# A change to a kernel

A Trainium2 kernel in Tile for eight cores. Each change is traced through the code before it is run; then its result is given, and at the end why.

## The inputs

From the reference program:

~~~python
kernel_name = 'mk_xattn_ffn_d1_seqx_r4_6b7252'
~~~

The reference program's inputs, by name, type and shape, before any split over the cores:

~~~text
x: bfloat16 [2, 512, 1024]
ctx_4096: bfloat16 [2, 1024, 1024]
L0_xattn_x1_scale: bfloat16 [1]
L0_xattn_x1_zp: bfloat16 [1]
L0_xattn_x2_scale: bfloat16 [1]
L0_xattn_x2_zp: bfloat16 [1]
L0_ffn_gate_w: bfloat16 [8, 1024]
L0_ffn_base_w: bfloat16 [1024, 1024]
L0_ffn_base_b: bfloat16 [1024]
L0_ffn_lora_A: bfloat16 [8, 16, 1024]
L0_ffn_lora_B: bfloat16 [8, 1024, 16]
~~~

## The kernel

This version passes the check below.

~~~python
from concourse import bass, mybir
from concourse.masks import make_identity
F32 = mybir.dt.float32
BF16 = mybir.dt.bfloat16
F16 = mybir.dt.float16
ALU = mybir.AluOpType
AF = mybir.ActivationFunctionType
P = 128
D = 1024
KT = 8
E = 8
R = 16
EPS = 1e-5
OFF = 1024.0
def input_shard_spec():
    return {
        "x": ("core_a", ("core_b", "hbm"), None),
        "ctx_4096": ("core_a", None, None),
    }
def kernel(tc, ins, outs):
    nc = tc.nc
    out = outs[0][:, :, :].flatten_outer_dims()
    x = ins["x"][:, :, :].flatten_outer_dims()
    ctx = ins["ctx_4096"][:, :, :].flatten_outer_dims()
    W, Bv = ins["L0_ffn_base_w"][:, :], ins["L0_ffn_base_b"]
    A = ins["L0_ffn_lora_A"][:, :, :].flatten_outer_dims()
    LB, G = ins["L0_ffn_lora_B"], ins["L0_ffn_gate_w"]
    sc = [ins[f"L0_xattn_{n}"] for n in ("x1_scale", "x1_zp", "x2_scale", "x2_zp")]
    with (
        tc.sbuf_pool(name="const", bufs=1) as cp,
        tc.sbuf_pool(name="work", bufs=1) as wp,
        tc.sbuf_pool(name="rot", bufs=3) as rp,
        tc.psum_pool(name="pst", bufs=3) as pst,
        tc.psum_pool(name="psm", bufs=1) as psm,
    ):
        scal = cp.tile([P, 4], BF16, name="scal")
        for i in range(4):
            nc.gpsimd.dma_start(scal[:, i : i + 1], sc[i][:].rearrange("(a b) -> a b", b=1).broadcast_to([P, 1]))
        xt = wp.tile([P, D], BF16, name="xt")
        nc.sync.dma_start(xt[:], x)
        ctxt = [wp.tile([P, D], BF16, name=f"ctx{k}") for k in range(KT)]
        wt = [wp.tile([P, D], BF16, name=f"w{k}") for k in range(KT)]
        for k in range(KT):
            (nc.sync if k % 2 else nc.scalar).dma_start(ctxt[k][:], ctx[k * P : (k + 1) * P, :])
        at = wp.tile([P, D], BF16, name="at")
        nc.sync.dma_start(at[:], A)
        gt = wp.tile([E, D], BF16, name="gt")
        nc.sync.dma_start(gt[:], G[:, :])
        bvt = wp.tile([1, D], BF16, name="bvt")
        nc.sync.dma_start(bvt[:], Bv[:].rearrange("(a b) -> a b", a=1))
        lbt = wp.tile([P, E, 8, R], BF16, name="lbt")
        nc.sync.dma_start(lbt[:], LB[:, :, :].rearrange("e (p j) r -> p e j r", j=8))
        for k in range(KT):
            (nc.sync if k % 2 else nc.scalar).dma_start(wt[k][:], W[k * P : (k + 1) * P, :])
        idh = cp.tile([P, P], F16, name="idh")
        make_identity(nc, idh[:])
        idb = cp.tile([P, P], BF16, name="idb")
        nc.vector.tensor_copy(idb[:], idh[:])
        onesc = cp.tile([P, 1], F16, name="onesc")
        nc.vector.memset(onesc[:], 1.0)
        onesr = cp.tile([1, P], BF16, name="onesr")
        nc.vector.memset(onesr[:], 1.0)
        epst = cp.tile([P, 1], F32, name="epst")
        nc.vector.memset(epst[:], EPS)
        sf = cp.tile([P, 4], F32, name="sf")
        nc.vector.tensor_copy(sf[:], scal[:])
        rs = cp.tile([P, 4], F32, name="rs")
        nc.vector.reciprocal(rs[:], sf[:])
        zo = cp.tile([P, 4], F32, name="zo")
        nc.vector.tensor_scalar(zo[:], sf[:], OFF, None, op0=ALU.add)
        cs = cp.tile([P, 1], F32, name="cs")
        nc.vector.tensor_mul(cs[:], sf[:, 0:1], sf[:, 2:3])
        rs1, z1o, rs2, z2o = rs[:, 0:1], zo[:, 1:2], rs[:, 2:3], zo[:, 3:4]
        def ln_scale(src, nm):
            st = cp.tile([P, 2, 6], F32, name=f"st{nm}")
            for h in range(2):
                nc.vector.bn_stats(st[:, h, :], src[:, h * 512 : (h + 1) * 512])
            mv = cp.tile([P, 2], F32, name=f"mv{nm}")
            nc.vector.bn_aggr(mv[:], st[:])
            sd = cp.tile([P, 1], F32, name=f"sd{nm}")
            nc.scalar.activation(sd[:], mv[:, 1:2], AF.Sqrt, bias=epst[:])
            rstd = cp.tile([P, 1], F32, name=f"rstd{nm}")
            nc.vector.reciprocal(rstd[:], sd[:])
            return mv[:, 0:1], rstd
        m1, rstd1 = ln_scale(xt, "1")
        a1 = cp.tile([P, 1], F32, name="a1")
        nc.vector.tensor_mul(a1[:], rstd1[:], rs1)
        b1 = cp.tile([P, 1], F32, name="b1")
        nc.vector.tensor_mul(b1[:], m1, a1[:])
        nc.vector.tensor_sub(b1[:], z1o, b1[:])
        q1 = wp.tile([P, D], F16, name="q1")
        nc.vector.tensor_scalar(q1[:], xt[:], a1[:], b1[:], op0=ALU.mult, op1=ALU.add)
        nc.vector.tensor_scalar(q1[:], q1[:], OFF, OFF + 255.0, op0=ALU.max, op1=ALU.min)
        q1T = wp.tile([P, KT, P], F16, name="q1T")
        tp = pst.tile([P, KT, P], F16, name="tp")
        for k in range(KT):
            nc.tensor.transpose(tp[:, k, :], q1[:, k * P : (k + 1) * P], idh[:])
        nc.vector.tensor_scalar(q1T[:], tp[:], z1o, None, op0=ALU.subtract)
        rsum = psm.tile([P, 1], F32, name="rsum")
        for k in range(KT):
            nc.tensor.matmul(rsum[:], q1T[:, k, :], onesc[:], start=k == 0, stop=k == KT - 1)
        corr = cp.tile([P, 1], F32, name="corr")
        nc.vector.tensor_mul(corr[:], z2o, cs[:])
        nc.vector.tensor_mul(corr[:], rsum[:], corr[:])
        xc = wp.tile([P, D], F32, name="xc")
        nc.vector.tensor_scalar(xc[:], xt[:], corr[:], None, op0=ALU.subtract)
        y = [psm.tile([P, 512], F32, name=f"y{h}") for h in range(2)]
        for k in range(KT):
            q2 = rp.tile([P, D], F16, name="q2")
            nc.vector.tensor_scalar(q2[:], ctxt[k][:], rs2, z2o, op0=ALU.mult, op1=ALU.add)
            nc.vector.tensor_scalar(q2[:], q2[:], OFF, OFF + 255.0, op0=ALU.max, op1=ALU.min)
            for h in range(2):
                nc.tensor.matmul(y[h][:], q1T[:, k, :], q2[:, h * 512 : (h + 1) * 512], start=k == 0, stop=k == KT - 1)
        WT = wp.tile([P, KT, D], BF16, name="WT")
        AT = wp.tile([P, KT, P + E], BF16, name="AT")
        BT = wp.tile([P, D], BF16, name="BT")
        tp = pst.tile([P, KT, P], BF16, name="tp")
        for k in range(KT):
            nc.tensor.transpose(tp[:, k, :], at[:, k * P : (k + 1) * P], idb[:])
        nc.scalar.copy(AT[:, :, 0:P], tp[:])
        tp = pst.tile([P, KT, P], BF16, name="tp")
        for k in range(KT):
            nc.tensor.transpose(tp[:, k, 0:E], gt[:, k * P : (k + 1) * P], idb[0:E, 0:E])
        nc.scalar.copy(AT[:, :, P:], tp[:, :, 0:E])
        tp = pst.tile([P, KT, P], BF16, name="tp")
        lb2 = wp.tile([P, 8, E, R], BF16, name="lb2")
        nc.gpsimd.tensor_copy(lb2[:].rearrange("p j e r -> p e j r"), lbt[:])
        for j in range(8):
            nc.tensor.transpose(tp[:, j, :], lb2[:, j].rearrange("p e r -> p (e r)"), idb[:])
        nc.scalar.copy(BT[:].rearrange("q (p j) -> q j p", j=8), tp[:])
        for o in range(KT):
            tp = pst.tile([P, KT, P], BF16, name="tp")
            for k in range(KT):
                nc.tensor.transpose(tp[:, k, :], wt[o][:, k * P : (k + 1) * P], idb[:])
            nc.scalar.copy(WT[:, :, o * P : (o + 1) * P], tp[:])
        bb = wp.tile([P, D], F32, name="bb")
        for h in range(2):
            z = psm.tile([P, 512], F32, name="z")
            nc.tensor.matmul(z[:], onesr[:], bvt[:, h * 512 : (h + 1) * 512], start=True, stop=True)
            nc.scalar.copy(bb[:, h * 512 : (h + 1) * 512], z[:])
        x2 = wp.tile([P, D], F32, name="x2")
        for h in range(2):
            s = slice(h * 512, (h + 1) * 512)
            nc.vector.scalar_tensor_tensor(x2[:, s], y[h][:], cs[:], xc[:, s], op0=ALU.mult, op1=ALU.add)
        m2, rstd2 = ln_scale(x2, "2")
        xn = wp.tile([P, D], BF16, name="xn")
        nc.vector.tensor_scalar(xn[:], x2[:], m2, rstd2[:], op0=ALU.subtract, op1=ALU.mult)
        nc.gpsimd.tensor_add(bb[:], bb[:], x2[:])
        xnT = wp.tile([P, KT, P], BF16, name="xnT")
        tp = pst.tile([P, KT, P], BF16, name="tp")
        for k in range(KT):
            nc.tensor.transpose(tp[:, k, :], xn[:, k * P : (k + 1) * P], idb[:])
        nc.vector.tensor_copy(xnT[:], tp[:])
        lg = psm.tile([P, P + E], F32, name="rsum")
        for k in range(KT):
            nc.tensor.matmul(lg[:], xnT[:, k, :], AT[:, k, :], start=k == 0, stop=k == KT - 1)
        o = [psm.tile([P, 512], F32, name=f"y{h}") for h in range(2)]
        for h in range(2):
            for k in range(KT):
                nc.tensor.matmul(o[h][:], xnT[:, k, :], WT[:, k, h * 512 : (h + 1) * 512], start=k == 0, stop=False)
        lgs = cp.tile([P, E], F32, name="lgs")
        nc.vector.tensor_copy(lgs[:], lg[:, P:])
        top = cp.tile([P, 8], F32, name="top")
        nc.vector.max(top[:], lgs[:])
        nm = cp.tile([P, 1], F32, name="nm")
        nc.vector.tensor_scalar(nm[:], top[:, 0:1], -1.0, None, op0=ALU.mult)
        ex = cp.tile([P, E], F32, name="ex")
        nc.scalar.activation(ex[:], lgs[:], AF.Exp, bias=nm[:])
        nc.vector.scalar_tensor_tensor(ex[:], lgs[:], top[:, 1:2], ex[:], op0=ALU.is_ge, op1=ALU.mult)
        den = cp.tile([P, 1], F32, name="den")
        nc.vector.tensor_reduce(den[:], ex[:], axis=mybir.AxisListType.X, op=ALU.add)
        nc.vector.reciprocal(den[:], den[:])
        nc.vector.tensor_scalar(ex[:], ex[:], den[:], 2.0, op0=ALU.mult, op1=ALU.mult)
        wl = cp.tile([P, E, R], BF16, name="wl")
        nc.vector.tensor_mul(wl[:], lg[:, 0:P].rearrange("p (e r) -> p e r", r=R), ex[:].unsqueeze(2).broadcast_to([P, E, R]))
        tpl = pst.tile([P, KT, P], BF16, name="tp")
        nc.tensor.transpose(tpl[:, 0, :], wl[:].rearrange("p e r -> p (e r)"), idb[:])
        wlT = cp.tile([P, P], BF16, name="wlT")
        nc.vector.tensor_copy(wlT[:], tpl[:, 0, :])
        mine = wp.tile([P, D], BF16, name="mine")
        for h in range(2):
            s = slice(h * 512, (h + 1) * 512)
            nc.tensor.matmul(o[h][:], wlT[:], BT[:, s], start=False, stop=True)
            nc.vector.tensor_add(mine[:, s], o[h][:], bb[:, s])
        every = wp.tile([P, 8, D], BF16, name="every")
        with tc.collective(replica_groups=[list(range(8))], shared_outs=[every[:]], sems=1) as cc:
            (recv,) = cc.sems
            cc.remote_dma_broadcast_einops(every[:], mine[:], remote_sem=recv, repeat="R p f -> S p R f")
            cc.wait_inc(recv, 16, acquire=[every[:]])
        nc.sync.dma_start(out.rearrange("(r p) f -> p r f", r=8), in_=every[:])
~~~

## The check

Each version is built for the chip and then run in the instruction-level simulator with its race detector on. The run must end, and the outputs must be finite and agree with the reference within bounds. A version can fail by a data race, a semaphore race, a deadlock, NaN or inf, wrong values, a read of memory that it has not written, or a refusal by the build. The simulator fills memory that was never written with NaN and refuses most reads of bytes that still belong to an earlier tile. Tile gives a tile its slot at its first write; tiles of one tag take their slots in the order in which the code first writes them, while other ready work may be reordered; a deadlock over slots is found when the kernel is built.

## Change 1, to the kernel above

~~~diff
--- before.py
+++ after.py
@@ -1,190 +1,320 @@
 from concourse import bass, mybir
+from concourse.libnrt import PhysicalAddress, get_dma_mask_from_physical, logical_to_physical_core_id
 from concourse.masks import make_identity
 F32 = mybir.dt.float32
 BF16 = mybir.dt.bfloat16
 F16 = mybir.dt.float16
 ALU = mybir.AluOpType
 AF = mybir.ActivationFunctionType
+ET = mybir.EngineType
 P = 128
 D = 1024
-KT = 8
 E = 8
 R = 16
 EPS = 1e-5
 OFF = 1024.0
+HALF = 512
 def input_shard_spec():
     return {
         "x": ("core_a", ("core_b", "hbm"), None),
         "ctx_4096": ("core_a", None, None),
     }
+def _phys(logical, arm):
+    return logical_to_physical_core_id(logical % 128, arm.node_id_4, trn_type="TRN2")
 def kernel(tc, ins, outs):
     nc = tc.nc
     out = outs[0][:, :, :].flatten_outer_dims()
     x = ins["x"][:, :, :].flatten_outer_dims()
     ctx = ins["ctx_4096"][:, :, :].flatten_outer_dims()
-    W, Bv = ins["L0_ffn_base_w"][:, :], ins["L0_ffn_base_b"]
+    W = ins["L0_ffn_base_w"][:, :]
+    Bv = ins["L0_ffn_base_b"]
     A = ins["L0_ffn_lora_A"][:, :, :].flatten_outer_dims()
-    LB, G = ins["L0_ffn_lora_B"], ins["L0_ffn_gate_w"]
+    LB, G = ins["L0_ffn_lora_B"][:, :, :], ins["L0_ffn_gate_w"][:, :]
     sc = [ins[f"L0_xattn_{n}"] for n in ("x1_scale", "x1_zp", "x2_scale", "x2_zp")]
+    v, s, g, pe, sy = nc.vector, nc.scalar, nc.gpsimd, nc.tensor, nc.sync
     with (
         tc.sbuf_pool(name="const", bufs=1) as cp,
         tc.sbuf_pool(name="work", bufs=1) as wp,
-        tc.sbuf_pool(name="rot", bufs=3) as rp,
         tc.psum_pool(name="pst", bufs=3) as pst,
         tc.psum_pool(name="psm", bufs=1) as psm,
     ):
-        scal = cp.tile([P, 4], BF16, name="scal")
-        for i in range(4):
-            nc.gpsimd.dma_start(scal[:, i : i + 1], sc[i][:].rearrange("(a b) -> a b", b=1).broadcast_to([P, 1]))
-        xt = wp.tile([P, D], BF16, name="xt")
-        nc.sync.dma_start(xt[:], x)
-        ctxt = [wp.tile([P, D], BF16, name=f"ctx{k}") for k in range(KT)]
-        wt = [wp.tile([P, D], BF16, name=f"w{k}") for k in range(KT)]
-        for k in range(KT):
-            (nc.sync if k % 2 else nc.scalar).dma_start(ctxt[k][:], ctx[k * P : (k + 1) * P, :])
-        at = wp.tile([P, D], BF16, name="at")
-        nc.sync.dma_start(at[:], A)
-        gt = wp.tile([E, D], BF16, name="gt")
-        nc.sync.dma_start(gt[:], G[:, :])
-        bvt = wp.tile([1, D], BF16, name="bvt")
-        nc.sync.dma_start(bvt[:], Bv[:].rearrange("(a b) -> a b", a=1))
-        lbt = wp.tile([P, E, 8, R], BF16, name="lbt")
-        nc.sync.dma_start(lbt[:], LB[:, :, :].rearrange("e (p j) r -> p e j r", j=8))
-        for k in range(KT):
-            (nc.sync if k % 2 else nc.scalar).dma_start(wt[k][:], W[k * P : (k + 1) * P, :])
-        idh = cp.tile([P, P], F16, name="idh")
-        make_identity(nc, idh[:])
-        idb = cp.tile([P, P], BF16, name="idb")
-        nc.vector.tensor_copy(idb[:], idh[:])
-        onesc = cp.tile([P, 1], F16, name="onesc")
-        nc.vector.memset(onesc[:], 1.0)
-        onesr = cp.tile([1, P], BF16, name="onesr")
-        nc.vector.memset(onesr[:], 1.0)
-        epst = cp.tile([P, 1], F32, name="epst")
-        nc.vector.memset(epst[:], EPS)
-        sf = cp.tile([P, 4], F32, name="sf")
-        nc.vector.tensor_copy(sf[:], scal[:])
-        rs = cp.tile([P, 4], F32, name="rs")
-        nc.vector.reciprocal(rs[:], sf[:])
-        zo = cp.tile([P, 4], F32, name="zo")
-        nc.vector.tensor_scalar(zo[:], sf[:], OFF, None, op0=ALU.add)
-        cs = cp.tile([P, 1], F32, name="cs")
-        nc.vector.tensor_mul(cs[:], sf[:, 0:1], sf[:, 2:3])
-        rs1, z1o, rs2, z2o = rs[:, 0:1], zo[:, 1:2], rs[:, 2:3], zo[:, 3:4]
-        def ln_scale(src, nm):
-            st = cp.tile([P, 2, 6], F32, name=f"st{nm}")
-            for h in range(2):
-                nc.vector.bn_stats(st[:, h, :], src[:, h * 512 : (h + 1) * 512])
-            mv = cp.tile([P, 2], F32, name=f"mv{nm}")
-            nc.vector.bn_aggr(mv[:], st[:])
-            sd = cp.tile([P, 1], F32, name=f"sd{nm}")
-            nc.scalar.activation(sd[:], mv[:, 1:2], AF.Sqrt, bias=epst[:])
-            rstd = cp.tile([P, 1], F32, name=f"rstd{nm}")
-            nc.vector.reciprocal(rstd[:], sd[:])
-            return mv[:, 0:1], rstd
-        m1, rstd1 = ln_scale(xt, "1")
-        a1 = cp.tile([P, 1], F32, name="a1")
-        nc.vector.tensor_mul(a1[:], rstd1[:], rs1)
-        b1 = cp.tile([P, 1], F32, name="b1")
-        nc.vector.tensor_mul(b1[:], m1, a1[:])
-        nc.vector.tensor_sub(b1[:], z1o, b1[:])
-        q1 = wp.tile([P, D], F16, name="q1")
-        nc.vector.tensor_scalar(q1[:], xt[:], a1[:], b1[:], op0=ALU.mult, op1=ALU.add)
-        nc.vector.tensor_scalar(q1[:], q1[:], OFF, OFF + 255.0, op0=ALU.max, op1=ALU.min)
-        q1T = wp.tile([P, KT, P], F16, name="q1T")
-        tp = pst.tile([P, KT, P], F16, name="tp")
-        for k in range(KT):
-            nc.tensor.transpose(tp[:, k, :], q1[:, k * P : (k + 1) * P], idh[:])
-        nc.vector.tensor_scalar(q1T[:], tp[:], z1o, None, op0=ALU.subtract)
-        rsum = psm.tile([P, 1], F32, name="rsum")
-        for k in range(KT):
-            nc.tensor.matmul(rsum[:], q1T[:, k, :], onesc[:], start=k == 0, stop=k == KT - 1)
-        corr = cp.tile([P, 1], F32, name="corr")
-        nc.vector.tensor_mul(corr[:], z2o, cs[:])
-        nc.vector.tensor_mul(corr[:], rsum[:], corr[:])
-        xc = wp.tile([P, D], F32, name="xc")
-        nc.vector.tensor_scalar(xc[:], xt[:], corr[:], None, op0=ALU.subtract)
-        y = [psm.tile([P, 512], F32, name=f"y{h}") for h in range(2)]
-        for k in range(KT):
-            q2 = rp.tile([P, D], F16, name="q2")
-            nc.vector.tensor_scalar(q2[:], ctxt[k][:], rs2, z2o, op0=ALU.mult, op1=ALU.add)
-            nc.vector.tensor_scalar(q2[:], q2[:], OFF, OFF + 255.0, op0=ALU.max, op1=ALU.min)
-            for h in range(2):
-                nc.tensor.matmul(y[h][:], q1T[:, k, :], q2[:, h * 512 : (h + 1) * 512], start=k == 0, stop=k == KT - 1)
-        WT = wp.tile([P, KT, D], BF16, name="WT")
-        AT = wp.tile([P, KT, P + E], BF16, name="AT")
-        BT = wp.tile([P, D], BF16, name="BT")
-        tp = pst.tile([P, KT, P], BF16, name="tp")
-        for k in range(KT):
-            nc.tensor.transpose(tp[:, k, :], at[:, k * P : (k + 1) * P], idb[:])
-        nc.scalar.copy(AT[:, :, 0:P], tp[:])
-        tp = pst.tile([P, KT, P], BF16, name="tp")
-        for k in range(KT):
-            nc.tensor.transpose(tp[:, k, 0:E], gt[:, k * P : (k + 1) * P], idb[0:E, 0:E])
-        nc.scalar.copy(AT[:, :, P:], tp[:, :, 0:E])
-        tp = pst.tile([P, KT, P], BF16, name="tp")
-        lb2 = wp.tile([P, 8, E, R], BF16, name="lb2")
-        nc.gpsimd.tensor_copy(lb2[:].rearrange("p j e r -> p e j r"), lbt[:])
-        for j in range(8):
-            nc.tensor.transpose(tp[:, j, :], lb2[:, j].rearrange("p e r -> p (e r)"), idb[:])
-        nc.scalar.copy(BT[:].rearrange("q (p j) -> q j p", j=8), tp[:])
-        for o in range(KT):
-            tp = pst.tile([P, KT, P], BF16, name="tp")
-            for k in range(KT):
-                nc.tensor.transpose(tp[:, k, :], wt[o][:, k * P : (k + 1) * P], idb[:])
-            nc.scalar.copy(WT[:, :, o * P : (o + 1) * P], tp[:])
-        bb = wp.tile([P, D], F32, name="bb")
-        for h in range(2):
-            z = psm.tile([P, 512], F32, name="z")
-            nc.tensor.matmul(z[:], onesr[:], bvt[:, h * 512 : (h + 1) * 512], start=True, stop=True)
-            nc.scalar.copy(bb[:, h * 512 : (h + 1) * 512], z[:])
-        x2 = wp.tile([P, D], F32, name="x2")
-        for h in range(2):
-            s = slice(h * 512, (h + 1) * 512)
-            nc.vector.scalar_tensor_tensor(x2[:, s], y[h][:], cs[:], xc[:, s], op0=ALU.mult, op1=ALU.add)
-        m2, rstd2 = ln_scale(x2, "2")
-        xn = wp.tile([P, D], BF16, name="xn")
-        nc.vector.tensor_scalar(xn[:], x2[:], m2, rstd2[:], op0=ALU.subtract, op1=ALU.mult)
-        nc.gpsimd.tensor_add(bb[:], bb[:], x2[:])
-        xnT = wp.tile([P, KT, P], BF16, name="xnT")
-        tp = pst.tile([P, KT, P], BF16, name="tp")
-        for k in range(KT):
-            nc.tensor.transpose(tp[:, k, :], xn[:, k * P : (k + 1) * P], idb[:])
-        nc.vector.tensor_copy(xnT[:], tp[:])
-        lg = psm.tile([P, P + E], F32, name="rsum")
-        for k in range(KT):
-            nc.tensor.matmul(lg[:], xnT[:, k, :], AT[:, k, :], start=k == 0, stop=k == KT - 1)
-        o = [psm.tile([P, 512], F32, name=f"y{h}") for h in range(2)]
-        for h in range(2):
-            for k in range(KT):
-                nc.tensor.matmul(o[h][:], xnT[:, k, :], WT[:, k, h * 512 : (h + 1) * 512], start=k == 0, stop=False)
-        lgs = cp.tile([P, E], F32, name="lgs")
-        nc.vector.tensor_copy(lgs[:], lg[:, P:])
-        top = cp.tile([P, 8], F32, name="top")
-        nc.vector.max(top[:], lgs[:])
-        nm = cp.tile([P, 1], F32, name="nm")
-        nc.vector.tensor_scalar(nm[:], top[:, 0:1], -1.0, None, op0=ALU.mult)
-        ex = cp.tile([P, E], F32, name="ex")
-        nc.scalar.activation(ex[:], lgs[:], AF.Exp, bias=nm[:])
-        nc.vector.scalar_tensor_tensor(ex[:], lgs[:], top[:, 1:2], ex[:], op0=ALU.is_ge, op1=ALU.mult)
-        den = cp.tile([P, 1], F32, name="den")
-        nc.vector.tensor_reduce(den[:], ex[:], axis=mybir.AxisListType.X, op=ALU.add)
-        nc.vector.reciprocal(den[:], den[:])
-        nc.vector.tensor_scalar(ex[:], ex[:], den[:], 2.0, op0=ALU.mult, op1=ALU.mult)
-        wl = cp.tile([P, E, R], BF16, name="wl")
-        nc.vector.tensor_mul(wl[:], lg[:, 0:P].rearrange("p (e r) -> p e r", r=R), ex[:].unsqueeze(2).broadcast_to([P, E, R]))
-        tpl = pst.tile([P, KT, P], BF16, name="tp")
-        nc.tensor.transpose(tpl[:, 0, :], wl[:].rearrange("p e r -> p (e r)"), idb[:])
-        wlT = cp.tile([P, P], BF16, name="wlT")
-        nc.vector.tensor_copy(wlT[:], tpl[:, 0, :])
-        mine = wp.tile([P, D], BF16, name="mine")
-        for h in range(2):
-            s = slice(h * 512, (h + 1) * 512)
-            nc.tensor.matmul(o[h][:], wlT[:], BT[:, s], start=False, stop=True)
-            nc.vector.tensor_add(mine[:, s], o[h][:], bb[:, s])
-        every = wp.tile([P, 8, D], BF16, name="every")
-        with tc.collective(replica_groups=[list(range(8))], shared_outs=[every[:]], sems=1) as cc:
-            (recv,) = cc.sems
-            cc.remote_dma_broadcast_einops(every[:], mine[:], remote_sem=recv, repeat="R p f -> S p R f")
-            cc.wait_inc(recv, 16, acquire=[every[:]])
-        nc.sync.dma_start(out.rearrange("(r p) f -> p r f", r=8), in_=every[:])
+        def col(nm, n=1, dt=F32):
+            return cp.tile([P, n], dt, name=nm)
+        ev = [wp.tile([P, 8, 512], BF16, name=f"ev{h}") for h in range(2)]
+        res = [wp.tile([P, 8, 512], BF16, name=f"res{h}") for h in range(2)]
+        mine = [wp.tile([P, 512], BF16, name=f"mine{h}") for h in range(2)]
+        with (
+            tc.manual_schedule(),
+            tc.collective(
+                replica_groups=[list(range(8))],
+                shared_outs=[ev[0][:], ev[1][:], res[0][:], res[1][:]],
+                sems=6,
+            ) as cc,
+        ):
+            scal = col("scal", 4, BF16)
+            xt = wp.tile([P, D], BF16, name="xt")
+            cv = ctx.rearrange("(h p j) n -> p h j n", h=2, j=4)
+            ct = [wp.tile([P, 2, D], BF16, name=f"ct{c}") for c in range(4)]
+            wsh = wp.tile([P, D], BF16, name="wsh")
+            at = wp.tile([P, D], BF16, name="at")
+            gt = wp.tile([E, D], BF16, name="gt")
+            bvt = wp.tile([1, D], BF16, name="bvt")
+            lbt = wp.tile([64, E, 256], BF16, name="lbt")
+            def load_ctx(c):
+                sy.dma_start(ct[c][:], cv[:, c // 2, (c % 2) * 2 : (c % 2) * 2 + 2, :])
+            for h in range(2):
+                sy.dma_start(xt[:, h * HALF : (h + 1) * HALF], x[:, h * HALF : (h + 1) * HALF])
+            load_ctx(0)
+            for i in range(4):
+                sy.dma_start(scal[:, i : i + 1], sc[i][:].rearrange("(a b) -> a b", b=1).broadcast_to([P, 1]))
+            load_ctx(1)
+            pid = nc.scalar.partition_id()
+            Wv = W.rearrange("(h r q) d -> h r q d", h=2, q=64)
+            for h in range(2):
+                s.dma_start(
+                    wsh[h * 64 : (h + 1) * 64, :],
+                    Wv[h, bass.ds(pid, 1)].rearrange("r q d -> (r q) d"),
+                )
+            load_ctx(2)
+            load_ctx(3)
+            sy.dma_start(at[:], A)
+            sy.dma_start(gt[:], G)
+            sy.dma_start(lbt[:], LB.rearrange("e (p j) r -> p e (j r)", j=16))
+            sy.dma_start(bvt[:], Bv[:].rearrange("(a b) -> a b", a=1))
+            zt = cp.tile([P, HALF], BF16, name="zt")
+            v.memset(zt[:], 0.0)
+            onesc = col("onesc", 1, F16)
+            v.memset(onesc[:], 1.0)
+            onesr = cp.tile([1, P], BF16, name="onesr")
+            v.memset(onesr[:], 1.0)
+            nhalf = col("nhalf")
+            v.memset(nhalf[:], -0.5)
+            warm = col("warm")
+            s.activation(warm[:], nhalf[:], AF.Sigmoid)
+            idh = cp.tile([P, P], F16, name="idh")
+            make_identity(nc, idh[:])
+            idb = cp.tile([P, P], BF16, name="idb")
+            v.tensor_copy(idb[:], idh[:])
+            dummy = psm.tile([P, HALF], F32, name="o0")
+            for _ in range(9):
+                pe.matmul(dummy[:], zt[:, 0:P], zt[:], start=True, stop=True)
+            st1 = cp.tile([P, 2, 6], F32, name="st1")
+            for h in range(2):
+                v.bn_stats(st1[:, h, :], xt[:, h * HALF : (h + 1) * HALF])
+            mv1 = col("mv1", 2)
+            v.bn_aggr(mv1[:], st1[:])
+            ve1 = col("ve1")
+            g.tensor_scalar(ve1[:], mv1[:, 1:2], 1.0, EPS, op0=ALU.mult, op1=ALU.add)
+            rstd1 = col("rstd1")
+            g.tensor_tensor(rstd1[:], ve1[:], nhalf[:], op=ALU.pow)
+            sf = col("sf", 4)
+            v.tensor_copy(sf[:], scal[:])
+            rs = col("rs", 4)
+            v.reciprocal(rs[:], sf[:])
+            zo = col("zo", 4)
+            v.tensor_scalar(zo[:], sf[:], OFF, None, op0=ALU.add)
+            rs1, z1o, rs2, z2o = rs[:, 0:1], zo[:, 1:2], rs[:, 2:3], zo[:, 3:4]
+            a1 = col("a1")
+            v.tensor_mul(a1[:], rstd1[:], rs1)
+            nb1 = col("nb1")
+            v.tensor_scalar(nb1[:], mv1[:, 0:1], a1[:], z1o, op0=ALU.mult, op1=ALU.subtract)
+            cs = col("cs")
+            g.tensor_mul(cs[:], sf[:, 0:1], sf[:, 2:3])
+            rcs = col("rcs")
+            g.tensor_mul(rcs[:], rs1, rs2)
+            hib = col("hib", 1, BF16)
+            g.tensor_copy(hib[:], rcs[:])
+            hif = col("hif")
+            g.tensor_copy(hif[:], hib[:])
+            lof = col("lof")
+            g.tensor_sub(lof[:], rcs[:], hif[:])
+            Lhi = cp.tile([P, P], BF16, name="Lhi")
+            g.tensor_scalar(Lhi[:], idb[:], hif[:], 0.0, op0=ALU.mult, op1=ALU.add)
+            Llo = cp.tile([P, P], BF16, name="Llo")
+            g.tensor_scalar(Llo[:], idb[:], lof[:], 0.0, op0=ALU.mult, op1=ALU.add)
+            ncz = col("ncz")
+            g.tensor_mul(ncz[:], cs[:], z2o)
+            q1 = wp.tile([P, D], F16, name="q1")
+            q1T = wp.tile([P, 2, 4, P], F16, name="q1T")
+            for h in range(2):
+                sl = slice(h * HALF, (h + 1) * HALF)
+                v.tensor_scalar(q1[:, sl], xt[:, sl], a1[:], nb1[:], op0=ALU.mult, op1=ALU.subtract)
+                v.tensor_scalar(q1[:, sl], q1[:, sl], OFF, OFF + 255.0, op0=ALU.max, op1=ALU.min)
+                tp = pst.tile([P, 4, P], F16, name="tp")
+                for j in range(4):
+                    pe.transpose(tp[:, j, :], q1[:, bass.ds(h * HALF + j, P, step=4)], idh[:])
+                if h == 0:
+                    v.tensor_scalar(q1T[:, h], tp[:], z1o, None, op0=ALU.subtract)
+                    tph = tp
+                else:
+                    nz1 = col("nz1")
+                    g.tensor_scalar(nz1[:], z1o, -1.0, 0.0, op0=ALU.mult, op1=ALU.add)
+                    s.activation(q1T[:, h], tp[:], AF.Identity, bias=nz1[:])
+            y = [psm.tile([P, HALF], F32, name=f"y{h}") for h in range(2)]
+            for h in range(2):
+                sl = slice(h * HALF, (h + 1) * HALF)
+                pe.matmul(y[h][:], Lhi[:], xt[:, sl], start=True, stop=False)
+                pe.matmul(y[h][:], Llo[:], xt[:, sl], start=False, stop=False)
+            tpw = pst.tile([P, 8, P], BF16, name="tp")
+            for k in range(8):
+                pe.transpose(tpw[:, k, :], wsh[:, k * P : (k + 1) * P], idb[:])
+            sh = wp.tile([P, 2, 8, 64], BF16, name="sh")
+            for h in range(2):
+                s.copy(sh[:, h], tpw[:, :, h * 64 : (h + 1) * 64])
+            rsum = psm.tile([P, 1], F32, name="sm")
+            for k in range(8):
+                pe.matmul(rsum[:], q1T[:, k // 4, k % 4, :], onesc[:], start=k == 0, stop=k == 7)
+            for h in range(2):
+                inc = cc.remote_dma_broadcast_einops(
+                    ev[h][:],
+                    sh[:, h].rearrange("p k q -> p (k q)"),
+                    remote_sem=cc.sems[h],
+                    repeat="R p f -> S p R f",
+                )
+                cc.wait_inc(cc.sems[h], inc, acquire=[ev[h][:]])
+            q2 = [wp.tile([P, 2, D], F16, name=f"q2_{c}") for c in range(4)]
+            nrs = rs2
+            for c in range(4):
+                for t in range(2):
+                    if t == 1 or c == 0:
+                        s.activation(q2[c][:, t], ct[c][:, t], AF.Identity, scale=rs2, bias=z2o)
+                    else:
+                        v.tensor_scalar(q2[c][:, t], ct[c][:, t], rs2, z2o, op0=ALU.mult, op1=ALU.add)
+                    v.tensor_scalar(q2[c][:, t], q2[c][:, t], OFF, OFF + 255.0, op0=ALU.max, op1=ALU.min)
+                    last = c == 3 and t == 1
+                    for h in range(2):
+                        pe.matmul(
+                            y[h][:],
+                            q1T[:, c // 2, (c % 2) * 2 + t, :],
+                            q2[c][:, t, h * HALF : (h + 1) * HALF],
+                            start=False,
+                            stop=last,
+                        )
+                if c == 2:
+                    tpa = pst.tile([P, 8, P], BF16, name="tp")
+                    for k in range(8):
+                        pe.transpose(tpa[:, k, :], at[:, k * P : (k + 1) * P], idb[:])
+                    tpg = pst.tile([P, 8, E], BF16, name="tp")
+                    for k in range(8):
+                        pe.transpose(tpg[:, k, :], gt[:, k * P : (k + 1) * P], idb[0:E, 0:E])
+            lb2 = wp.tile([64, 16, E, R], BF16, name="lb2")
+            g.tensor_copy(
+                lb2[:].rearrange("p j e r -> p e j r"),
+                lbt[:].rearrange("p e (j r) -> p e j r", r=R),
+            )
+            junk = wp.tile([P, HALF], BF16, name="junk")
+            ss = col("ss", 2)
+            v.tensor_scalar(junk[:], y[0][:], 1.0, None, op0=ALU.mult, op1=ALU.add, accum_out=ss[:, 0:1])
+            junk2 = wp.tile([P, HALF], BF16, name="junk2")
+            s.activation(junk2[:], y[1][:], AF.Identity, accum_out=ss[:, 1:2])
+            nmean = col("nmean")
+            v.tensor_scalar(nmean[:], ss[:, 0:1], ss[:, 1:2], -1.0 / D, op0=ALU.add, op1=ALU.mult)
+            xn = wp.tile([P, D], BF16, name="xn")
+            v.tensor_scalar(xn[:, 0:HALF], y[0][:], nmean[:], None, op0=ALU.add)
+            s.activation(xn[:, HALF:], y[1][:], AF.Identity, bias=nmean[:])
+            xnT = wp.tile([P, 8, P], BF16, name="xnT")
+            AT = wp.tile([P, 8, P + E], BF16, name="AT")
+            s.copy(AT[:, :, 0:P], tpa[:])
+            s.copy(AT[:, :, P:], tpg[:])
+            for h in range(2):
+                tp = pst.tile([P, 4, P], BF16, name="tp")
+                for k in range(4):
+                    pe.transpose(tp[:, k, :], xn[:, (h * 4 + k) * P : (h * 4 + k + 1) * P], idb[:])
+                v.tensor_copy(xnT[:, h * 4 : h * 4 + 4], tp[:])
+            vv = col("vv", 2)
+            for h in range(2):
+                s.activation(junk2[:], y[h][:], AF.Square, bias=nmean[:], accum_out=vv[:, h : h + 1])
+            ecs = col("ecs")
+            g.tensor_mul(ecs[:], rcs[:], rcs[:])
+            g.tensor_scalar(ecs[:], ecs[:], EPS, 0.0, op0=ALU.mult, op1=ALU.add)
+            vs = col("vs")
+            g.tensor_add(vs[:], vv[:, 0:1], vv[:, 1:2])
+            g.tensor_scalar(vs[:], vs[:], 1.0 / D, ecs[:], op0=ALU.mult, op1=ALU.add)
+            rstd = col("rstd")
+            g.tensor_tensor(rstd[:], vs[:], nhalf[:], op=ALU.pow)
+            rstd2 = col("rstd2")
+            v.tensor_scalar(rstd2[:], rstd[:], 2.0, None, op0=ALU.mult)
+            nrstd = col("nrstd")
+            v.tensor_scalar(nrstd[:], rstd[:], -1.0, None, op0=ALU.mult)
+            lg = psm.tile([P, P + E], F32, name="sm2")
+            for k in range(8):
+                pe.matmul(lg[:], xnT[:, k, :], AT[:, k, :], start=k == 0, stop=k == 7)
+            bt = psm.tile([P, HALF], F32, name="o0")
+            o = [psm.tile([P, HALF], F32, name=f"o{h}") for h in range(2)]
+            BT = wp.tile([P, D], BF16, name="BT")
+            tpb = pst.tile([P, 16, 64], BF16, name="tp")
+            for j in range(16):
+                pe.transpose(tpb[:, j, :], lb2[:, j].rearrange("p e r -> p (e r)"), idb[0:64, 0:64])
+            s.copy(BT[:].rearrange("q (p j) -> q j p", j=16), tpb[:])
+            corr = col("corr")
+            v.tensor_mul(corr[:], rsum[:], ncz[:])
+            ncorr = col("ncorr")
+            v.tensor_scalar(ncorr[:], corr[:], -1.0, None, op0=ALU.mult)
+            bb = wp.tile([P, D], F32, name="bb")
+            x2b = wp.tile([P, D], F32, name="x2b")
+            def mm2(h):
+                evv = ev[h][:].rearrange("p r (k q) -> p k r q", q=64)
+                for k in range(8):
+                    pe.matmul(o[h][:], xnT[:, k, :], evv[:, k], start=k == 0, stop=False)
+            mm2(0)
+            for h in range(2):
+                sl = slice(h * HALF, (h + 1) * HALF)
+                z = pst.tile([P, HALF], F32, name="tp")
+                pe.matmul(z[:], onesr[:], bvt[:, sl], start=True, stop=True)
+                s.activation(x2b[:, sl], y[h][:], AF.Identity, scale=cs[:], bias=ncorr[:])
+                v.tensor_add(x2b[:, sl], x2b[:, sl], z[:])
+            top = col("top", 8)
+            v.max(top[:], lg[:, P:])
+            nb = col("nb")
+            v.tensor_scalar(nb[:], top[:, 0:1], top[:, 1:2], nrstd[:], op0=ALU.add, op1=ALU.mult)
+            sg = col("sg", E)
+            s.activation(sg[:], lg[:, P:], AF.Sigmoid, scale=rstd2[:], bias=nb[:])
+            wm = col("wm", E)
+            v.scalar_tensor_tensor(wm[:], lg[:, P:], top[:, 1:2], sg[:], op0=ALU.is_ge, op1=ALU.mult)
+            wl = cp.tile([P, E, R], BF16, name="wl")
+            v.scalar_tensor_tensor(
+                wl[:],
+                lg[:, 0:P].rearrange("p (e r) -> p e r", r=R),
+                2.0,
+                wm[:].unsqueeze(2).broadcast_to([P, E, R]),
+                op0=ALU.mult,
+                op1=ALU.mult,
+            )
+            tpl = pst.tile([P, P], BF16, name="tp")
+            pe.transpose(tpl[:], wl[:].rearrange("p e r -> p (e r)"), idb[:])
+            wlT = cp.tile([P, P], BF16, name="wlT")
+            v.tensor_copy(wlT[:], tpl[:])
+            pe.matmul(o[0][:], wlT[:], BT[:, 0:HALF], start=False, stop=True)
+            v.scalar_tensor_tensor(mine[0][:], o[0][:], rstd[:], x2b[:, 0:HALF], op0=ALU.mult, op1=ALU.add)
+            mm2(1)
+            pe.matmul(o[1][:], wlT[:], BT[:, HALF:], start=False, stop=True)
+            v.scalar_tensor_tensor(mine[1][:], o[1][:], rstd[:], x2b[:, HALF:], op0=ALU.mult, op1=ALU.add)
+            outv = out.rearrange("(r p) f -> p r f", p=P)
+            for arm in tc.SwitchCoreId([ET.Pool, ET.SP]):
+                me = arm.logical % 8
+                base = arm.logical - me
+                if me:
+                    dst = _phys(base, arm)
+                    mask = get_dma_mask_from_physical(arm.pa.phys, dst)
+                    pa = PhysicalAddress.from_phys(dst)
+                    for h in range(2):
+                        cc.remote_dma(
+                            res[h][:, me, :],
+                            mine[h][:],
+                            remote_sem=cc.sems[2 + 2 * h + (me >= 4)],
+                            pid=pa.pnc,
+                            routing_id=pa.rid,
+                            dma_engine_mask=mask,
+                        )
+                else:
+                    incs = [0, 0]
+                    for r in range(1, 8):
+                        m = get_dma_mask_from_physical(_phys(base + r, arm), arm.pa.phys)
+                        incs[r >= 4] += m.bit_count()
+                    for h in range(2):
+                        sy.dma_start(outv[:, 0, h * HALF : (h + 1) * HALF], mine[h][:])
+                        cc.wait_inc(cc.sems[2 + 2 * h], incs[0], acquire=[res[h][:, 1:4]])
+                        sy.dma_start(outv[:, 1:4, h * HALF : (h + 1) * HALF], res[h][:, 1:4])
+                    for h in range(2):
+                        cc.wait_inc(cc.sems[3 + 2 * h], incs[1], acquire=[res[h][:, 4:8]])
+                        sy.dma_start(outv[:, 4:8, h * HALF : (h + 1) * HALF], res[h][:, 4:8])
~~~

### Trace

1. Hunks in order.
 - Imports and constants: adds the address helpers, `ET` and `HALF`, and drops `KT`. `_phys` is new.
 - Pools: `rot` goes. `pst` stays at `bufs=3`, `psm` at `bufs=1`.
 - `ev`, `res`, `mine` are split by half. The body moves under `tc.manual_schedule()` and one `tc.collective` with six semaphores.
 - Loads: `ct[c]` holds context rows in `(h p j)` order. `wsh` holds 128 rows of W chosen by `partition_id()`. `lbt` becomes 64 partitions.
 - Setup: `zt`, `nhalf`, warm-up `activation`, and nine matmuls into `dummy`, PSUM name `o0`. LN1 uses `pow` on GpSimd.
 - `Lhi`, `Llo`, `q1T`; `y0`, `y1` seeded by matmul; the W shard is transposed into `sh`; `rsum` takes PSUM name `sm`.
 - Two broadcasts into `ev[h]` with `cc.sems[0]`, `cc.sems[1]`.
 - Context loop, then `xn`, `xnT`, `AT`, variance, and `lg` under PSUM name `sm2`.
 - `bt` (name `o0`), `o` (names `o0`, `o1`), `BT`, the bias tiles `z` in `pst` under name `tp`, gate, LoRA, `mine`.
 - Gather: cores 1 to 7 send to core 0 with semaphores 2 to 5; core 0 stores `out`.

2. Context indexing. `cv = ctx.rearrange("(h p j) n -> p h j n", h=2, j=4)` puts row h*512 + 4p + j at partition p. The transposes take `q1[:, bass.ds(h * HALF + j, P, step=4)]`, column h*512 + j + 4p. Trip c=0, t=0 uses `q1T[:, 0, 0]` with h=0, j=0. Trip c=2, t=1 uses `q1T[:, 1, 1]`, where `ct[2]` holds h=1, j=0..1. Trip c=3, t=1 uses `q1T[:, 1, 3]` with h=1, j=3. The contraction indices match on all eight trips.

3. Are the `y` seeds kept? `pe.matmul(y[h][:], Lhi[:], ..., start=True, stop=False)` opens each half, and every later matmul into it has `start=False`. y0 and y1 have separate tags, so neither group's start clears the other's bits. The stop falls only at c=3, t=1. `Lhi + Llo` carries 1/cs in two bf16 parts, and `x2b` is scaled by `cs` with `ncorr`. The arithmetic agrees with the residual form.

4. W shards. `Wv` has h=2, r=8, q=64, so core r holds output columns h*512 + r*64 + q. `sh[:, h]` is [128, 8, 64], 512 elements, equal to one r row of `ev[h]`. `evv` gives `p k r q`, so the operand for k is [128, 8, 64], 512 columns in r, q order. The matmul output is [128, 512], one bank. This closes.

5. Gate and scaling. `xn` is only centred and `o` is multiplied by `rstd` at the end, so `wl` needs an unnormalised low-rank term, and it has one. `nb` = -(t1+t2)*rstd and scale 2*rstd: at the top entry the sigmoid argument is rstd*(t1-t2), the two-way softmax; at the second its negative. `is_ge` masks the rest, and the factor 2.0 is retained. `ecs` scales EPS by rcs squared, right for a variance in x/cs units.

6. PSUM space. The names serve as tags: the version before already relied on this, since `lg` with `name="rsum"` shares the single slot of `rsum`, and its lists in `bufs=1` pools hold distinct live tiles only because their names differ. Distinct names now drawn from `psm`:
 - `o0` (`dummy`, `bt`, `o[0]`), 512 F32, 2048 bytes;
 - `y0`, `y1`, 2048 bytes each;
 - `sm` (`rsum`, 4 bytes, padded to a bank);
 - `sm2` (`lg`, 136 F32, 544 bytes, padded to a bank);
 - `o1`, 2048 bytes.
 That is six tags at one slot each, six banks.

7. `pst` draws one tag, `tp`. Its largest shapes are [P, 8, P] BF16 = 2048 bytes, [P, 16, 64] BF16 = 2048, and the F32 `z`, 512*4 = 2048. None exceeds a bank, so three slots take three banks. The total is 6 + 3 = 9 banks, or 18432 bytes per partition. The Trainium skill's PSUM page gives eight banks of 2 KiB, 16384 bytes per partition.

8. Does anything reduce this? Before, `psm` had `rsum`, `y0`, `y1`, `z`, four banks; with `pst` at three it came to seven. The change drops `z` from `psm` but adds `o0`, `o1` and splits `sm` from `sm2`. Both pools are opened in one `with` and stay open to the end, so their areas coexist. `bt` adds no tag. Could `sm` and `sm2` lie in one bank? Together they need 548 bytes, but PSUM slots are padded to a bank each. Could lifetimes separate the tags anyway? At `mm2(0)`, `y0`/`y1` are still to be read by `x2b`, `lg` by the gate, and `rsum` by `corr` just before, yet each tag holds its own slot regardless of liveness. The ninth bank has no place, and the build meets this before any instruction executes.

9. The `tp` rotation, for later faults. First writes run `tp` h=0, `tp` h=1, `tpw`, `tpa`, `tpg`, two `xn` tiles, `tpb`, two `z`, `tpl`. `tpa` takes the slot freed by the `q1T` subtract; the second `xn` tile takes the one freed by `s.copy(AT[:, :, 0:P], tpa[:])`, written earlier in the code. No cycle shows there.

10. Gather semaphores. Senders use `cc.sems[2 + 2 * h + (me >= 4)]`: h=0 gives 2 or 3, h=1 gives 4 or 5. Core 0 waits on 2, 4 with `incs[0]` for cores 1 to 3 and on 3, 5 with `incs[1]` for 4 to 7, acquiring exactly the slices it then stores. Counts are summed from the same mask function with the same source and destination. Distinct slices prevent overlap. Only core 0 stores `out`, while all eight stored before; the check's treatment of the other cores' outputs is not in the printed lines.

11. Operand legality. GpSimd works on SBUF operands only: `mv1`, `rcs`, `idb`, `vv`, `lbt`. PSUM reads such as `rsum`, `y`, `lg` and `z` go to Vector or Scalar, and each Vector instruction there has only one PSUM tensor input. No narrow Vector or Scalar write goes to PSUM.

12. Weighing. The arithmetic, broadcast layout and semaphore split close on the lines quoted. The PSUM total does not: six `psm` tags plus three `tp` slots need nine banks of eight. This is independent of the schedule and precedes any run. The forecast is a build refusal for lack of PSUM space; the residual doubt is whether pool space is in fact held per tag for the pool's whole life.

Verdict before the run: the build refuses it (chance of passing: 9 in 100).

### Result

The version was refused by the build.

~~~text
ValueError: Not enough space for pool "psm" with 12 kb per partition, max_allocated=0 in MemoryType.PSUM. There was 5 banks left
Pool allocated at kernel.py:47
~~~

## Trying a fix

Steps 6 to 8 found this: pool "psm" needs 12 kb, its six tags, while "pst" at `bufs=3` leaves the 5 banks reported. One bank must go; two `tp` slots suffice.

~~~diff
--- before.py
+++ after.py
@@ -36,5 +36,5 @@
         tc.sbuf_pool(name="const", bufs=1) as cp,
         tc.sbuf_pool(name="work", bufs=1) as wp,
-        tc.psum_pool(name="pst", bufs=3) as pst,
+        tc.psum_pool(name="pst", bufs=2) as pst,
         tc.psum_pool(name="psm", bufs=1) as psm,
     ):
~~~

Two `tp` slots and six `psm` banks make exactly eight. The new risk is a slot deadlock, but each `tp` tile's first write follows, in the code, the last read of the tile two before it; `tpa` and `tpg` fill both slots, and their copies into `AT` precede the first `xn` tile. The remaining doubt is a second fault in the semaphores or the gather, never yet executed. Chance of passing: 80 in 100.

The patched version passed the check.

The run confirms that eight banks suffice and that two `tp` slots cause no deadlock. It passed in the simulator and was not run on a chip. The patch cures the fault, since the space asked for itself falls, and adds no wait to the program beyond slot reuse. It gives up the third `tp` slot, and with it some room for transposes to run ahead of their copies.

## Why change 1 failed

The rule is that pools open together share eight PSUM banks per partition, and that a pool is charged one padded slot per distinct tag (here each tile's name) times `bufs`, whatever the lifetimes, for tiles placed without `offset=`. The bank count comes from the Trainium skill's PSUM page, and the refusal and the pass together bear out the charge per name. Before the change, four names in `psm` beside the same three `tp` slots made seven banks, so one bank stood free.

On a chip. The build refuses this version, so no program exists and nothing reaches a chip.

The trace in hindsight. Steps 6 to 8 decided it, and they hold. The result settles step 12's doubt, "whether pool space is in fact held per tag for the pool's whole life": the six tags were charged together. Step 9 traced the rotation with three slots; the patched version passes with two. Step 10 left the other cores' outputs open, and matched increment counts without seeing the mask function. The refusal tested neither, but the patched version keeps those lines and passes.

To carry over. When slots are cut or two names are merged to save a bank, check that the earlier tile's last read stands before the first write of the later tile that takes its slot.
